# A change to a kernel

A Trainium2 kernel in Tile. Each change is traced through the code before it is run; then its result is given, and at the end why.

## The kernel

This version passes the check below.

~~~python
from contextlib import ExitStack
import concourse.bass as bass
import concourse.tile as tile
from concourse import mybir
from concourse._compat import with_exitstack
F32 = mybir.dt.float32
AF = mybir.ActivationFunctionType
ALU = mybir.AluOpType
PSUM = bass.MemoryType.PSUM
P = 128
HALF = 512
STEPS = 5
EPS = 1e-5
SQ = 32
NSQ = P // SQ
W3A, W3B, W4A, W4B, W5A, W5B, U3, U5, WG = range(9)
B3, B4, B5, BU3, BU5 = range(5)
R11, R21, R22, T1, T2, T3, T4 = range(7)
S1, S2, S4 = range(3)
LIGHT, ANY, BLOCK = range(3)
PLACES = (2, 3, 5, 6, 7)
UNITS = ((0, 0), (1, 1), (0, 1), (1, 0))
@with_exitstack
def tile_two_gnn_layers(
    ctx: ExitStack,
    tc: tile.TileContext,
    x: bass.AP,
    adjT: bass.AP,
    weights: bass.AP,
    biases: bass.AP,
    gbias: bass.AP,
    out: bass.AP,
):
    nc = tc.nc
    pin = tc.keep_in_program_order
    B, N, D = x.shape
    NC = N // P
    NH = N // HALF
    CH = HALF // P
    lo, hi = bass.ts(0, HALF), bass.ts(1, HALF)
    const = ctx.enter_context(tc.tile_pool(name="const", bufs=1))
    pre = ctx.enter_context(tc.tile_pool(name="pre", bufs=4))
    nat = ctx.enter_context(tc.tile_pool(name="nat", bufs=4))
    flip = ctx.enter_context(tc.tile_pool(name="flip", bufs=2))
    sums = ctx.enter_context(tc.tile_pool(name="sums", bufs=3))
    tr = ctx.enter_context(tc.tile_pool(name="tr", bufs=6))
    agg = ctx.enter_context(tc.tile_pool(name="agg", bufs=4))
    work = ctx.enter_context(tc.tile_pool(name="work", bufs=4))
    small = ctx.enter_context(tc.tile_pool(name="small", bufs=2))
    dram = ctx.enter_context(tc.tile_pool(name="dram", bufs=1, space=bass.MemoryType.DRAM))
    ps_m = ctx.enter_context(tc.tile_pool(name="ps_m", bufs=3, space=PSUM))
    ps_g = ctx.enter_context(tc.tile_pool(name="ps_g", bufs=5, space=PSUM))
    def dma(out, in_):
        pin(nc.sync.dma_start(out=out, in_=in_))
    def load_x(b):
        xt = pre.tile([P, NC, D], F32, tag="xt", name=f"xt_{b}")
        dma(xt, x[b].rearrange("(p c) d -> p c d", c=NC))
        return xt
    xts = {b: load_x(b) for b in range(2)}
    adj_op = const.tile([P, 7, CH, HALF], F32, tag="adj", name="adj_op")
    r12 = [agg.tile([P, 2, HALF], F32, tag="mT", name=f"r12_{i}") for i in range(2)]
    for slot, kh in ((R11, 0), (R21, 1)):
        dma(adj_op[:, slot], adjT[:, bass.ts(kh, CH), 0:HALF])
    for i in range(2):
        dma(r12[i], adjT[:, bass.ts(i, 2), HALF:N])
    dma(adj_op[:, R22], adjT[:, bass.ts(1, CH), HALF:N])
    for b in range(2, 4):
        xts[b] = load_x(b)
    gb = const.tile([P, D], F32, tag="gb", name="gb")
    dma(gb, gbias.to_broadcast([P, D]))
    w_sb = const.tile([P, 9, D], F32, tag="w", name="w_sb")
    dma(w_sb, weights)
    b_sb = const.tile([P, 5], F32, tag="b", name="b_sb")
    dma(b_sb, biases)
    mhalf = const.tile([P, NC], F32, tag="mhalf", name="mhalf")
    pin(nc.gpsimd.memset(mhalf, -0.5))
    def adj_sums(slots):
        for c in slots:
            pin(nc.vector.tensor_sub(adj_op[:, T1, c], r12[c // 2][:, c % 2], adj_op[:, R11, c]))
            pin(nc.vector.tensor_sub(adj_op[:, T2, c], adj_op[:, R22, c], adj_op[:, T1, c]))
            pin(nc.vector.tensor_sub(adj_op[:, T3, c], adj_op[:, R22, c], r12[c // 2][:, c % 2]))
            pin(nc.vector.tensor_sub(adj_op[:, T4, c], adj_op[:, R21, c], adj_op[:, T2, c]))
    bsum = const.tile([P, 3], F32, tag="bsum", name="bsum")
    def weight_sums():
        for wa, wb in ((W3A, W3B), (W4A, W4B), (W5A, W5B)):
            pin(nc.vector.tensor_add(w_sb[:, wa, :], w_sb[:, wa, :], w_sb[:, wb, :]))
        pin(nc.vector.tensor_sub(w_sb[:, W3A, :], w_sb[:, W3A, :], w_sb[:, W4A, :]))
        for i, (ba, bb) in enumerate(((B3, BU3), (B4, BU3), (B5, BU5))):
            pin(nc.vector.tensor_add(bsum[:, i : i + 1], b_sb[:, ba : ba + 1], b_sb[:, bb : bb + 1]))
    def normalize(dst, src, nm, then):
        stats, mv, ve, rstd, nmr = {}, {}, {}, {}, {}
        def statistics(i, cs):
            if i not in stats:
                stats[i] = small.tile([P, NC, 6], F32, tag="stats", name=f"stats_{nm}{i}")
            for c in cs:
                pin(nc.vector.bn_stats(stats[i][:, c, :], src[i][:, c, :]))
        def scales(i):
            mv[i] = small.tile([P, NC, 2], F32, tag="mv", name=f"mv_{nm}{i}")
            for c in range(NC):
                pin(nc.vector.bn_aggr(mv[i][:, c, :], stats[i][:, c, :]))
            ve[i] = small.tile([P, NC], F32, tag="ve", name=f"ve_{nm}{i}")
            pin(nc.vector.tensor_scalar_add(ve[i], mv[i][:, :, 1], EPS))
            rstd[i] = small.tile([P, NC], F32, tag="rstd", name=f"rstd_{nm}{i}")
            pin(nc.gpsimd.tensor_tensor(rstd[i], ve[i], mhalf, ALU.pow))
        def shift(i):
            nmr[i] = small.tile([P, NC], F32, tag="nmr", name=f"nmr_{nm}{i}")
            pin(
                nc.vector.scalar_tensor_tensor(
                    nmr[i], mv[i][:, :, 0], -1.0, rstd[i], ALU.mult, ALU.mult
                )
            )
        def relu(i):
            for c in range(NC):
                pin(
                    nc.scalar.activation(
                        dst[i][:, :, c],
                        src[i][:, c, :],
                        AF.Relu,
                        bias=nmr[i][:, c : c + 1],
                        scale=rstd[i][:, c : c + 1],
                    )
                )
        first, second = range(CH), range(CH, NC)
        yield ANY
        statistics(0, range(NC))
        yield ANY
        scales(0)
        statistics(1, first)
        yield ANY
        shift(0)
        statistics(1, second)
        scales(1)
        relu(0)
        then(0)
        yield ANY
        shift(1)
        relu(1)
        then(1)
    def pair_sums(hN, nm):
        s = sums.tile([P, 3, D, CH], F32, tag="s", name=f"s_{nm}")
        (l11, l12), (l21, l22) = [(h[:, :, 0:CH], h[:, :, CH:NC]) for h in hN]
        pin(nc.vector.tensor_add(s[:, S1], l21, l22))
        pin(nc.vector.tensor_sub(s[:, S2], s[:, S1], l11))
        def others():
            pin(nc.vector.tensor_sub(l21, l11, l21))
            pin(nc.vector.tensor_sub(s[:, S4], l12, s[:, S2]))
        return s, others
    def product(bank, left, right, start=True):
        for c in range(CH):
            pin(
                nc.tensor.matmul(
                    bank,
                    left[:, :, c],
                    right[c],
                    start=start and c == 0,
                    stop=c == CH - 1,
                    skip_group_check=True,
                )
            )
    def operand(slot):
        return [adj_op[:, slot, c] for c in range(CH)]
    def quadrants(hN):
        return [(h[:, :, 0:CH], h[:, :, CH:NC]) for h in hN]
    def transposed_pair(nm):
        return [agg.tile([P, N], F32, tag="mT", name=f"mT_{nm}_{i}") for i in range(2)]
    def aggregate(hN, s, nm, place):
        def bank(k):
            return ps_m.tile([P, HALF], F32, tag="pm", name=f"pm{k}_{nm}")
        def kept(k, src):
            t = agg.tile([P, HALF], F32, tag=f"k{k}", name=f"{k}_{nm}", bufs=1)
            pin(nc.scalar.copy(t, src))
            return t
        (l11, l12), (s3, l22) = quadrants(hN)
        mT = transposed_pair(nm)
        a = bank("a")
        product(a, l11, operand(R11))
        p1 = kept("p1", a)
        place(1)
        b = bank("b")
        product(b, l12, operand(R21))
        pin(nc.vector.tensor_add(mT[0][:, lo], b, p1))
        place(2)
        product(a, s[:, S2], operand(T2), start=False)
        u2 = kept("u2", a)
        place(3)
        c = bank("c")
        product(c, s[:, S1], operand(T1))
        p5 = kept("p5", c)
        place(4)
        product(a, s3, operand(T3), start=False)
        pin(nc.vector.tensor_add(mT[1][:, hi], a, p5))
        place(5)
        product(c, s[:, S4], operand(R22), start=False)
        pin(nc.vector.tensor_add(mT[0][:, hi], c, u2))
        place(6)
        product(a, l22, operand(T4), start=False)
        pin(nc.scalar.copy(mT[1][:, lo], a))
        place(7)
        return mT
    def aggregate_plainly(hN, nm, place):
        (l11, l12), (l21, l22) = quadrants(hN)
        mT = transposed_pair(nm)
        r12_op = [r12[c // 2][:, c % 2] for c in range(CH)]
        k = 0
        for cols, upper, lower in ((lo, operand(R11), operand(R21)), (hi, r12_op, operand(R22))):
            banks = [ps_g.tile([P, HALF], F32, tag="pg", name=f"pq_{nm}_{i}_{k}") for i in range(2)]
            for right, lefts in ((upper, (l11, l21)), (lower, (l12, l22))):
                for i in range(2):
                    product(banks[i], lefts[i], right, start=right is upper)
                    if right is lower:
                        pin(nc.scalar.copy(mT[i][:, cols], banks[i]))
                    k += 1
                    place(k)
        return mT
    def scratch_for(kind, nm):
        scratch = dram.tile([P, N], F32, tag=f"{kind}_{nm}", name=f"{kind}_{nm}")
        return scratch, scratch.rearrange("(a y) (k f) -> k y a f", a=NSQ, k=NSQ)
    def by_blocks(hN, k):
        return hN[bass.ts(k, SQ)].rearrange("y (a e) j -> y a (e j)", e=SQ)
    def natural_tile(nm, tag="hN"):
        return nat.tile([P, D, NC], F32, tag=tag, name=f"{tag}_{nm}")
    def natural_from(hT, nm):
        stored = []
        for i in range(2):
            sq = flip.tile([P, NSQ, SQ, NC], F32, tag="sq", name=f"sq_{nm}_{i}")
            for nh in range(NH):
                js = bass.ts(nh, CH)
                pin(
                    nc.vector.transpose(
                        sq[:, :, :, js].rearrange("p k e j -> p j k e"),
                        hT[i][:, bass.ts(nh, HALF)].rearrange("p (j k e) -> p j k e", j=CH, k=NSQ),
                    )
                )
            scratch, blocks = scratch_for("fn", f"{nm}_{i}")
            dma(scratch, sq.rearrange("p k e j -> p (k e j)"))
            stored.append(blocks)
        hN = []
        for i in range(2):
            h = natural_tile(f"{nm}_{i}")
            for k in range(NSQ):
                dma(by_blocks(h, k), stored[i][k])
            hN.append(h)
        return hN
    def transposed_from(scratch, nm):
        sq = flip.tile([P, NSQ, SQ, NC], F32, tag="sq", name=f"sqt_{nm}")
        dma(sq.rearrange("p k e j -> p (k e j)"), scratch)
        hT = tr.tile([P, N], F32, tag="hT", name=f"hT_{nm}")
        def squares():
            for nh in range(NH):
                js = bass.ts(nh, CH)
                pin(
                    nc.vector.transpose(
                        hT[:, bass.ts(nh, HALF)].rearrange("p (j k e) -> p j k e", j=CH, k=NSQ),
                        sq[:, :, :, js].rearrange("p k e j -> p j k e"),
                    )
                )
        return hT, squares
    parked = {}
    x1s = {}
    def prelude(pair, kept=None):
        both = (2 * pair, 2 * pair + 1)
        first = pair == 0
        for b in both:
            if b not in xts:
                xts[b] = load_x(b)
        xt = [xts.pop(b) for b in both]
        yield LIGHT
        h0 = [natural_tile(f"a{b}", "hP") for b in both]
        def add_bias(i):
            for c in range(NC):
                pin(nc.gpsimd.tensor_add(xt[i][:, c, :], xt[i][:, c, :], gb))
        yield from normalize(h0, xt, f"a{pair}", add_bias)
        if not first:
            yield ANY
            s, others = pair_sums(h0, f"a{pair}")
            yield ANY
            others()
        yield BLOCK
        if first:
            aT = aggregate_plainly(h0, f"a{pair}", place)
        else:
            aT = aggregate(h0, s, f"a{pair}", place if kept is not None else lambda k: None)
        for units in (UNITS[:2], UNITS[2:]):
            yield ANY
            for i, g in units:
                pt = ps_g.tile([P, CH, D], F32, tag="pg", name=f"po_{both[i]}_{g}")
                for j in range(CH):
                    pin(
                        nc.tensor.matmul(
                            pt[:, j, :],
                            aT[i][:, bass.ts(g * CH + j, P)],
                            w_sb[:, WG, :],
                            start=True,
                            stop=True,
                        )
                    )
                half = xt[i][:, bass.ts(g, CH), :]
                pin(nc.vector.tensor_add(half, pt, half))
        for i, b in enumerate(both):
            x1s[b] = dram.tile([P, NC, D], F32, tag=f"x1d_{b}", name=f"x1d_{b}")
        hN = [natural_tile(f"b{b}", "hP") for b in both]
        parked[pair] = []
        def park(i):
            scratch, blocks = scratch_for("ft", f"{both[i]}")
            for k in range(NSQ):
                dma(blocks[k], by_blocks(hN[i], k))
            dma(x1s[both[i]], xt[i])
            parked[pair].append((scratch, blocks))
        yield from normalize(hN, xt, f"b{pair}", park)
        if kept is not None:
            kept[pair] = hN
    background = {"gen": None, "kind": None}
    todo = []
    def proceed():
        background["kind"] = next(background["gen"], None)
    def preludes(first):
        for pair in range(first, B // 2):
            yield from prelude(pair)
    fixed = {}
    def place(k):
        if k in fixed:
            for piece in fixed.pop(k):
                piece()
        elif k in (5, 6) and todo:
            todo.pop(0)()
        elif background["kind"] == LIGHT or (background["kind"] == ANY and k in PLACES):
            proceed()
    def put(k, piece):
        fixed.setdefault(k, []).append(piece)
    def gates(mT, hT, nm):
        def view(t, u):
            return t[u[0]][:, bass.ts(u[1], HALF)]
        def add(bank, w, moving, start, stop):
            pin(
                nc.tensor.matmul(
                    bank, w_sb[:, w, :], moving, start=start, stop=stop, skip_group_check=True
                )
            )
        banks, rh, z = {}, {}, {}
        for u in UNITS:
            tag = f"{nm}_{u[0]}{u[1]}"
            pg = ps_g.tile([P, HALF], F32, tag="pg", name=f"pr_{tag}")
            add(pg, W4A, view(mT, u), True, False)
            add(pg, U3, view(hT, u), False, True)
            r = work.tile([P, HALF], F32, tag="r", name=f"r_{tag}")
            pin(nc.scalar.activation(r, pg, AF.Sigmoid, bias=bsum[:, 1:2]))
            pin(nc.vector.tensor_mul(r, r, view(hT, u)))
            banks[u], rh[u] = pg, r
        for u in UNITS:
            add(banks[u], W3A, view(mT, u), False, True)
            t = work.tile([P, HALF], F32, tag="z", name=f"z_{nm}_{u[0]}{u[1]}")
            pin(nc.scalar.activation(t, banks[u], AF.Sigmoid, bias=bsum[:, 0:1]))
            z[u] = t
        for u in UNITS:
            tag = f"{nm}_{u[0]}{u[1]}"
            pg = ps_g.tile([P, HALF], F32, tag="pg", name=f"pv_{tag}")
            add(pg, W5A, view(mT, u), True, False)
            add(pg, U5, rh[u], False, True)
            hv = work.tile([P, HALF], F32, tag="hv", name=f"hv_{tag}", bufs=3)
            pin(nc.scalar.activation(hv, pg, AF.Tanh, bias=bsum[:, 2:3]))
            h = view(hT, u)
            pin(nc.vector.tensor_sub(hv, hv, h))
            pin(nc.vector.tensor_mul(hv, hv, z[u]))
            pin(nc.vector.tensor_add(h, h, hv))
    pairs = B // 2
    kept = {}
    one, two = prelude(0, kept), prelude(1, kept)
    def run(gen, n):
        for _ in range(n):
            next(gen, None)
    def later(gen, n=1):
        return lambda: run(gen, n)
    state = {}
    def sums_of(i):
        st = state[i]
        st["s"], others = pair_sums(st["hN"], st["nm"])
        others()
    def begin(i, pair, hN):
        state[i] = {"pair": pair, "step": 0, "hN": hN, "nm": f"b{pair}"}
    def transposes(i, pair):
        both = [transposed_from(parked[pair][k][0], f"{2 * pair + k}") for k in range(2)]
        state[i]["next hT"] = [hT for hT, _ in both]
        return [squares for _, squares in both]
    def start_first():
        begin(0, 0, kept[0])
        sums_of(0)
        for k, piece in enumerate(transposes(0, 0)):
            put(3 + k, piece)
    def start_second():
        begin(1, 1, kept[1])
        sums_of(1)
    run(one, 6)
    put(1, lambda: adj_sums(range(0, 2)))
    put(2, lambda: adj_sums(range(2, 4)))
    put(4, later(two, 3))
    put(5, later(two, 2))
    put(6, later(two, 1))
    put(8, later(two, 2))
    run(one, 1)
    put(1, later(one, 3))
    put(2, later(one, 1))
    put(3, later(one, 1))
    put(5, later(one, 1))
    put(7, start_first)
    run(two, 1)
    weight_sums()
    def step(i):
        st = state[i]
        pair, n = st["pair"], st["step"]
        nm = f"{pair}_{n}"
        if n == 0:
            hT = st["hT"] = st.pop("next hT")
        last = n == STEPS - 1
        follower = pair + 2
        if last and follower < pairs:
            for k, piece in enumerate(transposes(i, follower)):
                put(2 + k, piece)
            new = [natural_tile(f"{follower}_{k}", "hP") for k in range(2)]
            for k in range(2):
                for q in range(NSQ):
                    dma(by_blocks(new[k], q), parked[follower][k][1][q])
        hT = st["hT"]
        mT = aggregate(st["hN"], st["s"], nm, place)
        gates(mT, hT, nm)
        hN = natural_from(hT, nm)
        st["step"] += 1
        st["hN"], st["nm"] = hN, nm
        if not last:
            put(7, lambda: sums_of(i))
            return
        for k in range(2):
            todo.append(output(2 * pair + k, hN[k]))
        if follower < pairs:
            nxt = st["next hT"]
            begin(i, follower, new)
            state[i]["next hT"] = nxt
            put(7, lambda: sums_of(i))
        else:
            st["pair"] = None
    def output(b, h):
        x1 = pre.tile([P, NC, D], F32, tag="xt", name=f"x1_{b}")
        dma(x1, x1s[b])
        def piece():
            view = x1.rearrange("p j d -> p d j")
            pin(nc.vector.tensor_add(view, view, h))
            dma(out[b].rearrange("(p c) d -> p c d", c=NC), x1)
        return piece
    def between():
        if background["kind"] == BLOCK:
            proceed()
    put(1, later(two, 3))
    put(2, later(two, 1))
    put(5, later(two, 1))
    put(6, later(two, 1))
    put(7, start_second)
    step(0)
    for k, piece in enumerate(transposes(1, 1)):
        put(2 + k, piece)
    background["gen"] = preludes(2)
    proceed()
    step(1)
    while any(st["pair"] is not None for st in state.values()):
        for i in range(2):
            if state[i]["pair"] is not None:
                between()
                step(i)
    for piece in todo:
        piece()
def kernel(**inputs):
    import numpy as np
    import concourse.bacc as bacc
    from concourse.bass_utils import run_bass_kernel_spmd
    def at(name):
        return np.asarray(inputs[name])
    B, N, D = at("x").shape
    nch = N // P
    adj = at("adj").reshape(P, nch, P, nch)
    mats = []
    for name in ("L1_gnn_w3_w", "L1_gnn_w4_w", "L1_gnn_w5_w"):
        w = at(name)
        mats += [w[:, :D].T, w[:, D:].T]
    mats += [at("L1_gnn_u3_w").T, at("L1_gnn_u5_w").T, at("L0_gnn_weight")]
    cols = [at(f"L1_gnn_{n}_b") for n in ("w3", "w4", "w5", "u3", "u5")]
    laid = {
        "x": at("x"),
        "adjT": adj.transpose(2, 3, 1, 0).reshape(P, nch, N),
        "weights": np.stack(mats, axis=1),
        "biases": np.stack(cols, axis=1),
        "gbias": at("L0_gnn_bias").reshape(1, D),
    }
    nc = bacc.Bacc("TRN2", target_bir_lowering=False, num_devices=1)
    arrays, args = {}, []
    for name, a in laid.items():
        a = np.ascontiguousarray(a)
        arrays[f"in_{name}_dram"] = a
        args.append(nc.dram_tensor(f"in_{name}_dram", a.shape, mybir.dt.from_np(a.dtype), kind="ExternalInput").ap())
    args.append(nc.dram_tensor("out_0_dram", (B, N, D), F32, kind="ExternalOutput").ap())
    with tile.TileContext(nc) as tc:
        tile_two_gnn_layers(tc, *args)
    r = run_bass_kernel_spmd(nc, [arrays], core_ids=[0])
    return r.results[0]["out_0_dram"]
~~~

## The check

Each version is built for the chip and then run in the instruction-level simulator with its race detector on. The run must end, and the outputs must be finite and agree with the reference within bounds. A version can fail by a data race, a semaphore race, a deadlock, NaN or inf, wrong values, a read of memory that it has not written, or a refusal by the build. The simulator fills memory that was never written with NaN and refuses most reads of bytes that still belong to an earlier tile. Tile gives a tile its slot at its first write; tiles of one tag take their slots in the order in which the code first writes them, while other ready work may be reordered; a deadlock over slots is found when the kernel is built.

## Change 1, to the kernel above

~~~diff
--- before.py
+++ after.py
@@ -17,7 +17,7 @@
 B3, B4, B5, BU3, BU5 = range(5)
 R11, R21, R22, T1, T2, T3, T4 = range(7)
 S1, S2, S4 = range(3)
-LIGHT, ANY, BLOCK = range(3)
+LIGHT, ANY, BLOCK, HOLD = range(4)
 PLACES = (2, 3, 5, 6, 7)
 UNITS = ((0, 0), (1, 1), (0, 1), (1, 0))
 @with_exitstack
@@ -313,8 +313,12 @@
     todo = []
     def proceed():
         background["kind"] = next(background["gen"], None)
+    loaded = set()
     def preludes(first):
         for pair in range(first, B // 2):
+            before = pair - 1 - pair % 2
+            while before >= first and before not in loaded:
+                yield HOLD
             yield from prelude(pair)
     fixed = {}
     def place(k):
@@ -414,11 +418,14 @@
         follower = pair + 2
         if last and follower < pairs:
             for k, piece in enumerate(transposes(i, follower)):
-                put(2 + k, piece)
+                put(6 + k, piece)
             new = [natural_tile(f"{follower}_{k}", "hP") for k in range(2)]
             for k in range(2):
                 for q in range(NSQ):
                     dma(by_blocks(new[k], q), parked[follower][k][1][q])
+            loaded.add(follower)
+            if background["kind"] == HOLD:
+                proceed()
         hT = st["hT"]
         mT = aggregate(st["hN"], st["s"], nm, place)
         gates(mT, hT, nm)
~~~

### Trace

1. The diff in order.
- A fourth kind, `HOLD` = 3, is added. It touches no buffer.
- `loaded` and a `while ... yield HOLD` loop in `preludes` delay the DMAs and tiles of a later prelude (tags `xt`, `hP`).
- `put(2 + k, piece)` becomes `put(6 + k, piece)`. The vector transposes from `sq` into `hT` move from places 2, 3 to places 6, 7 of a last step.
- After the `new` loads (tag `hP`), `loaded.add(follower)` runs, and a held generator advances once.

2. The hold condition, by number. Pair 2: `before` = 2-1-0 = 1, and 1 >= 2 is false. Pair 3: `before` = 3-1-1 = 1, free. Pair 4: `before` = 3, held until 3 is in `loaded`. Pair 5: 3. Pair 6: 5. B is not printed. With pairs = 4 the hold never acts; with pairs >= 5 it does.

3. Can `HOLD` stick for ever? `place` advances only LIGHT or ANY, and `between` only BLOCK. The new `proceed()` is the sole exit. At pair 0's last step `loaded` = {2}, so it yields HOLD again. At pair 1's last step 3 is added, and prelude 4 runs to its LIGHT. No endless Python loop.

4. Are preludes 2 and 3 parked in time? One prelude yields LIGHT, six ANY, BLOCK, six ANY. Pair 1 step 0 advances at places 1, 5, 6. Later steps advance at 2, 3, 5, 6, also at 4 where the kind is LIGHT and in `between` where it is BLOCK, place 7 being taken by `sums_of`. Prelude 2 ends at place 3 of pair 0 step 2, prelude 3 at place 3 of pair 1 step 3. Both precede `parked[2]` and `parked[3]`. Preludes 4 and 5 have eight full steps after pair 1's last one, less the places used for output pieces. That is roughly the need, and not the earliest question.

5. `sq` (bufs=2) and `hT` (bufs=6). Both `sqt` tiles are loaded at the step's start and read at places 6 and 7, still before `natural_from` writes its own `sq`. Three pairs of `hT` are six tiles. "next hT" is written before the follower's step 0. These close.

6. What else used place 6? `place` tests `if k in fixed` first, and only then `elif k in (5, 6) and todo: todo.pop(0)()`. With transposes at 2 and 3, a last step popped two output pieces. Now place 6 is fixed, so it pops only one, at place 5.

7. Which buffers do those pieces hold? `output` takes `pre.tile(... tag="xt")`, bufs=4, and issues `dma(x1, x1s[b])` at once. The tile is freed only after the piece's `tensor_add` and its DMA to `out`. `dma` pins every transfer in program order on sync.

8. `xt` by hand for pairs >= 5.
- Pair 0's last step: xt_6 and xt_7 were parked at pair 1 step 3. Prelude 4 is held. At its end x1_0 and x1_1 are loaded: two slots, todo = [0, 1].
- Pair 1's last step: `new` loads are issued, then `proceed()` enters prelude 4, whose `load_x` writes xt_8 and xt_9: four slots full.
- Place 5 pops piece 0: the add, then the store of x1_0. Place 6 runs the transpose. Piece 1 stays in `todo`.
- At the end `output(2)` loads x1_2 into x1_0's slot once its store is done. `output(3)` loads x1_3 and needs one more slot.

9. Can any slot come free before that load? x1_2 was just written and its piece is later. x1_1's piece runs no earlier than place 5 of the following step, and its store to `out` is pinned on sync behind the x1_3 load. xt_8 and xt_9 are released by `park`, whose `dma(x1s[...], xt[i])` also lies behind it on sync. Every release of the four holders sits after the waiting DMA on the same ordered queue. That is a cycle.

10. Did the earlier order avoid it? Places 5 and 6 popped pieces 0 and 1 in pair 1's last step, so both slots were free for x1_2 and x1_3 while xt_8 and xt_9 held the others. Moving the transposes creates the cycle.

11. With pairs = 4 there is no xt_8: x1_0 to x1_3 fit four slots, and remaining pieces drain later. The outcome depends on B. A hold that acts only from pair 4 on suggests more than four pairs, but no printed line fixes it.

12. `hP` (bufs=4): the hold keeps prelude 4's `h0` behind pair 3's `new` loads, which lowers pressure there. No unwritten read arises, since each deferred piece still precedes its reader.

13. Forecast: the first fault is the `xt` slot cycle on sync, certain for five or more pairs and found at build time. Only a batch of eight or fewer escapes it.

Verdict before the run: it deadlocks (chance of passing: 20 in 100).

### Result

The version deadlocked.

~~~text
DeadlockException: Deadlock detected!
Tile hP_a9_2379 (needed by I-2602, InstActivation from kernel.py::115) is waiting for a slot of tag 'hP' of pool 'nat' (bufs=4); all of that tag's slots are held by hP_2_1_2196, hP_3_0_2355, hP_3_1_2356, hP_a8_2378.
Tile x1_3_2542 (needed by I-2543, InstDMACopy from kernel.py::54) is waiting for a slot of tag 'xt' of pool 'pre' (bufs=4); all of that tag's slots are held by x1_1_2347, x1_2_2540, xt_8_2365, xt_9_2367.
If the tiles on a line above must be live at the same time, raise bufs= for their tag or give some of them another tag.
  line 505, in kernel: with tile.TileContext(nc) as tc:
~~~

## Trying a fix

The `xt` line is the cycle of steps 8 and 9. The `hP` line is a second one, which step 12 missed. `proceed()` in pair 1's last step starts prelude 4 there; places 1 to 3 take it through `scales(0)`. In pair 2's step 0, place 2 writes hP_a8 into hP_2_0's slot, and place 3 issues `relu(1)` for hP_a9. hP_2_1 is still read by `s3` and `l22`. ScalarE holds the later `kept("p5", c)` behind `relu(1)`; the `S4` product needs that copy, and the `l22` product follows it on TensorE. So hP_2_1 never frees. Prelude 4 must start after pair 2's step 0, when both its `hP` tiles and enough `xt` tiles are released. Moving the transposes back would cure only `xt`.

~~~diff
--- before.py
+++ after.py
@@ -317,5 +317,5 @@
     def preludes(first):
         for pair in range(first, B // 2):
-            before = pair - 1 - pair % 2
+            before = pair - 2 - pair % 2
             while before >= first and before not in loaded:
                 yield HOLD
@@ -424,7 +424,4 @@
                 for q in range(NSQ):
                     dma(by_blocks(new[k], q), parked[follower][k][1][q])
-            loaded.add(follower)
-            if background["kind"] == HOLD:
-                proceed()
         hT = st["hT"]
         mT = aggregate(st["hN"], st["s"], nm, place)
@@ -433,4 +430,8 @@
         st["step"] += 1
         st["hN"], st["nm"] = hN, nm
+        if n == 0:
+            loaded.add(pair)
+            if background["kind"] == HOLD:
+                proceed()
         if not last:
             put(7, lambda: sums_of(i))
~~~

By the end of pair 2's step 0, output pieces 0, 1 and 2 have run, so only x1_3 holds an `xt` slot when xt_8 and xt_9 load. hP_2_0 and hP_2_1 have had their last products before hP_a8 is written. The risk is a late prelude: counted by places, prelude 4 parks at place 3 of pair 2's step 2 and prelude 5 at place 3 of pair 3's step 3, both before their use. No buffer grows, so a pass is likely. Chance of passing: 87 in 100.

The patched version passed the check.

The run confirms the patch for the simulator; it was not run on a chip. The patch cures both cycles and keeps the transposes at places 6 and 7. It gives up prelude 4's overlap with pair 1's last step and pair 2's step 0. `place` still skips a pop beside a fixed piece. "would cure only `xt`" is false: refilled places 2 and 3 would push both activations into pair 3's step 0. Nor "must" all of prelude 4 wait until that step has ended: with the pops where they are, its `xt` loads had to follow piece 1 at place 5 of pair 2's step 0, and `relu(1)` had to follow `kept("p5", c)` on ScalarE.

## Why change 1 failed

The deciding rule: while four live tiles fill `bufs=4`, the write of a fifth waits, and it deadlocks when every release of the four depends on work that is pinned behind that write.

Before the change, places 5 and 6 popped both pieces, and by recount `relu(0)` and `relu(1)` of prelude 4 came at places 5 and 6 of pair 0 step 4, ahead of pair 3's `new` loads. In the patched version they come at place 6 of pair 3 step 0 and place 2 of pair 2 step 1.

On a chip. The build stops while the instructions are being ordered, so no program exists and nothing reaches a chip.

The trace in hindsight. The forecast of a deadlock was right. Steps 6 to 9 decided it: their `xt` cycle is the second line of the message, holder for holder.
Step 12 is false where it says "lowers pressure there": the hold puts `h0` behind pair 3's `new` loads, so `hP_3_0` and `hP_3_1` already hold two slots when `relu(1)` asks for one in pair 2's step 0.
Steps 3, 4 and 8 hold on a recount: prelude 3 ends at place 3 of pair 1 step 3, so the generator is already at HOLD in pair 0's last step and yields HOLD again.
Step 11 left B open; xt_9 and hP_a9 show at least ten batch entries.

To carry over. When a piece moves to another numbered place, recount both what it displaces there and what background work advances into the vacated places, then list the live tiles of every tag those touch against its `bufs`. Where a tag is full, ask whether one holder can be released without any work that is queued behind the waiting write.
